# A change to a kernel

A Trainium2 kernel in raw Bass. Each change is traced through the code before it is run; then its result is given, and at the end why.

## The inputs

From the reference program:

~~~python
kernel_name = 'mk_gnn_ffn_d1_gnn_r8_b538a9'
_drawn_inputs = setup_inputs
def setup_inputs(seed: int=0):
    np.random.seed(seed)
    _w = jnp.asarray
    def _rec_inputs():
        import jax
        import jax.numpy as jnp
        _gk = jax.random.key(seed)
        x = -6.415e-05 + 1 * jax.random.normal(jax.random.fold_in(_gk, 1), (2500, 512), jnp.float32)
        src = jax.random.randint(jax.random.fold_in(_gk, 2), (80000,), 0, 2500, jnp.int32)
        dst = jax.random.randint(jax.random.fold_in(_gk, 3), (80000,), 0, 2500, jnp.int32)
        _o = jnp.argsort(dst, stable=True)
        src = src[_o]
        dst = dst[_o]
        return (x, src, dst)
    x, src, dst = _rec_inputs()
    def _L0_gnn_setup():
        import jax, jax.numpy as jnp
        import numpy as np
        N_NODES = 2500
        key = jax.random.key(seed)
        ks = jax.random.split(key, 6)
        d = 512
        E = 80000
        x = jax.random.normal(ks[0], (N_NODES, d), dtype=jnp.float32)
        edge_index = jax.random.randint(ks[1], (2, E), 0, N_NODES, dtype=jnp.int64)
        s = 1.0 / np.sqrt(d)
        W1 = jax.random.uniform(ks[2], (d, d), jnp.float32, -s, s)
        b1 = jax.random.uniform(ks[3], (d,), jnp.float32, -s, s)
        W2 = jax.random.uniform(ks[4], (d, d), jnp.float32, -s, s)
        b2 = jax.random.uniform(ks[5], (d,), jnp.float32, -s, s)
        return {'x': x, 'edge_index': edge_index, 'W1': W1, 'b1': b1, 'W2': W2, 'b2': b2}
    _L0_gnn_all = _L0_gnn_setup()
    _L0_gnn_in = {k: v for k, v in _L0_gnn_all.items() if k in ('W1', 'b1', 'W2', 'b2')}
    del _L0_gnn_all
    def _L0_ffn_setup():
        import jax, jax.numpy as jnp
        import numpy as np
        B, L, D, H, E, K = (8, 1024, 512, 256, 8, 2)
        SCALE = 0.02
        key = jax.random.key(seed)
        ks = jax.random.split(key, 6)
        return {'x': jax.random.normal(ks[0], (B, L, D), dtype=jnp.float32), 'Wg': jax.random.normal(ks[1], (D, E), dtype=jnp.float32) * SCALE, 'W1': jax.random.normal(ks[2], (E, D, H), dtype=jnp.float32) * SCALE, 'b1': jax.random.normal(ks[3], (E, H), dtype=jnp.float32) * SCALE, 'W2': jax.random.normal(ks[4], (E, H, D), dtype=jnp.float32) * SCALE, 'b2': jax.random.normal(ks[5], (E, D), dtype=jnp.float32) * SCALE}
    _L0_ffn_all = _L0_ffn_setup()
    _L0_ffn_in = {k: v for k, v in _L0_ffn_all.items() if k in ('Wg', 'W1', 'b1', 'W2', 'b2')}
    del _L0_ffn_all
    return {'x': x, 'src': src, 'dst': dst, 'L0_gnn_W1': _L0_gnn_in['W1'], 'L0_gnn_b1': _L0_gnn_in['b1'], 'L0_gnn_W2': _L0_gnn_in['W2'], 'L0_gnn_b2': _L0_gnn_in['b2'], 'L0_ffn_Wg': _L0_ffn_in['Wg'], 'L0_ffn_W1': _L0_ffn_in['W1'], 'L0_ffn_b1': _L0_ffn_in['b1'], 'L0_ffn_W2': _L0_ffn_in['W2'], 'L0_ffn_b2': _L0_ffn_in['b2']}
def setup_inputs(seed=0):
    import zlib
    import numpy as np
    out = dict(_drawn_inputs(seed))
    spreads = {}
    factors = {'L0_gnn_b1': 8.0, 'L0_gnn_b2': 3.601, 'L0_ffn_b1': 36.336, 'L0_ffn_b2': 6.562}
    for name, (base, spread) in spreads.items():
        noise = np.random.default_rng([zlib.crc32(name.encode()), seed]).standard_normal(out[name].shape)
        drawn = base * np.exp(spread * noise) if base else spread * noise
        out[name] = jnp.asarray(drawn.astype(out[name].dtype))
    for name, factor in factors.items():
        out[name] = (out[name] * factor).astype(out[name].dtype)
    return out
~~~

## The kernel

This version passes the check below. Parts that the changes do not touch are left out, as marked.

~~~python
from contextlib import ExitStack
import concourse.bass as bass
from concourse import mybir
F32 = mybir.dt.float32
F32R = mybir.dt.float32r
F16 = mybir.dt.float16
BF16 = mybir.dt.bfloat16
I32 = mybir.dt.int32
U32 = mybir.dt.uint32
ALU = mybir.AluOpType
ACT = mybir.ActivationFunctionType
AX = mybir.AxisListType
N, D, E = 2500, 512, 80000
P = 125
T = N // P
KC = D // 128
CH = 128
NCH = E // CH
CPP = NCH // P
W = 20
NW = N // W
# ... lines 22 to 31 stand in the diff
RING = 4
NE, H, HC = 8, 256, 2
B = 256
NB = (2 * N + NE * (B - 1)) // B
# ... lines 36 to 38 left out
PAD = 512
SCALE = 32768.0
XB = 3
RAWS = 3
# ... lines 43 to 54 stand in the diff
    with ctx:
        def sem(name):
# ... lines 57 to 63 stand in the diff
        counts_d = nc.dram_tensor("counts_d", [2, 128, T, N], BF16).ap()
        keep = allocator(ctx)
        eps_t = keep("eps_t", [128, 1], F32)
        table_t = keep("table_t", [1, 1], F32)
        ident = keep("ident", [128, 128], F32)
        ones = keep("ones", [P, 1], F32)
        flag_i = keep("flag_i", [1, 1], I32)
        range_row = keep("range_row", [1, 2 * NW + 1], I32)
        iota_e = keep("iota_e", [P, NE], F32)
        Wg_sb = keep("Wg_sb", [128, KC, NE], F32)
# ... lines 74 to 76 left out
        graph = ExitStack()
        sb = allocator(graph)
        z_hi = sb("z_hi", [P, T, D], F16)
# ... lines 80 to 87 stand in the diff
        gen_counts = gb("gen_counts", [128, 2, T, W], BF16)
# ... lines 89 to 95 stand in the diff
        last_hi, last_lo = (allocator(closing)(n, [128, KC, GN], F32R) for n in ("last_hi", "last_lo"))
        closing.close()
        hot_key = sb("hot_key", [128, RING, SL, MH], F16)
        hot_lo = sb("hot_lo", [128, RING, SL, 128], F16)
        b1_col = sb("b1_col", [128, KC], F32)
        w1_scale = sb("w1_scale", [128, KC], F32)
        b2_row = sb("b2_row", [P, D], F32)
        key_w = sb("key_w", [128, NW, SL, 2], F16)
        lo_w = sb("lo_w", [128, NW, SL, 2], F16)
        iota_key = sb("iota_key", [128, MH], F16)
        iota_lo = sb("iota_lo", [128, 128], F16)
        win_base = sb("win_base", [128, 2, NW], F32)
        self_row = sb("self_row", [128, 255], F16)
        self_cols = sb("self_cols", [128, MW], F16)
        early = ExitStack()
        sb = allocator(early)
        x_in = sb("x_in", [P, 2 * HALF, D], F32)
        first_use = ExitStack()
        W1_size = allocator(first_use)("W1_size", [128, KC, D], F32)
        first_use.close()
        W2_raw = sb("W2_raw", [128, KC, D], F32)
        W1_sb = sb("W1_sb", [128, KC, D], F32)
        W1_most = sb("W1_most", [128, D], F32)
        w1_most = sb("w1_most", [128, KC], F32)
        w1_inverse = sb("w1_inverse", [128, KC], F32)
        xn = sb("xn", [P, 3, D], F32)
        xT = sb("xT", [128, 2, KC * P], F32)
        z = sb("z", [P, ZF, D], F32)
        stat1 = sb("stat1", [P, T, 6], F32)
        mv1 = sb("mv1", [P, T, 2], F32)
        std1 = sb("std1", [P, T], F32)
        rstd1 = sb("rstd1", [P, T], F32)
        shift1 = sb("shift1", [P, T], F32)
# ... lines 129 to 136 stand in the diff
        chunk_up = sb("chunk_up", [NW, NCH], F32)
# ... lines 138 to 149 stand in the diff
        W2_hi, W2_lo = (sb(n, [128, KC, D], F32R) for n in ("W2_hi", "W2_lo"))
        gate_x = sb("gate_x", [128, 4, KC * P], F32)
        h1 = sb("h1", [128, KC, GN], F32)
        h1_hi = sb("h1_hi", [128, KC, GN], F32R)
        h1_lo = sb("h1_lo", [128, KC, GN], F32R)
        x_res = sb("x_res", [P, 4, D], F32)
        x2 = sb("x2", [P, 4, D], F32)
        xt = sb("xt", [P, 4, D], F32)
# ... lines 158 to 161 left out
        sb = allocator(ffn)
        w_raw = sb("w_raw", [128, RAWS, 2, KC * H], F32)
        w1_hi, w1_lo, w2_hi, w2_lo = [], [], [], []
        for e in range(NE):
            if e == NE - 1:
                spread = ExitStack()
                at_row = allocator(spread)("at_row", [P, 2 * T, 128], F16)
                at_tile = allocator(spread)("at_tile", [P, 2 * T, NT], F16)
                spread.close()
            for name, tensors, shape in (("w1_hi", w1_hi, [128, KC, H]), ("w1_lo", w1_lo, [128, KC, H]),
                                         ("w2_hi", w2_hi, [128, HC, D]), ("w2_lo", w2_lo, [128, HC, D])):
                tensors.append(sb(f"{name}_{e}", shape, F32R))
        eb1_col = sb("eb1_col", [128, NE * HC], F32)
        token_i = sb("token_i", [128, NT], I32)
        expert_i = sb("expert_i", [1, NB], I32)
# ... lines 177 to 196 left out
        sb = allocator(route)
        before = sb("before", [P, P], F16)
# ... lines 199 to 211 left out
        dest_tile16 = sb("dest_tile16", [P, 2 * T, 2], F16)
        dest_row = sb("dest_row", [P, 2 * T, 2], F16)
        iota_128 = sb("iota_128", [P, 128], F16)
        iota_nt = sb("iota_nt", [P, NT], F16)
        iota_n = sb("iota_n", [P, 2, T, 2], F16)
# ... lines 217 to 221 left out
        sb = allocator(work)
        xg = sb("xg", [128, XB, 2, D], F32)
        x_now = sb("x_now", [128, 2, D], F32)
        xT_hi, xT_lo = (sb(n, [128, KC, B], F32R) for n in ("xT_hi", "xT_lo"))
        b2_now = sb("b2_now", [128, 2, D], F32)
        parts = ExitStack()
        token_part = allocator(parts)("token_part", [P, 2 * T, 2, NT], F16)
# ... lines 229 to 231 left out
        y = sb("y", [128, 2, 2, D], F32)
        work.close()
        ffn.close()
        psum = ctx.enter_context(nc.psum_tensor("psum", [128, 8, 512], F32))
        WIN, AGG, SM = 0, 2, 6
# ... lines 237 to 243 stand in the diff
            "hot_ready win_done counts_ready counts_final agg_main agg_done relu_ready h1_hi_ready h1_split "
            "mlp2_done x2_ready std2_ready xt_ready res_in_a res_in_b res_in_c res_in_d res_sum x2_out_a x2_out_b x2_out_c x2_out_d xt_turned xt_T_ready gate_done "
            "gate_taken top_ready topi_ready dve_step act_step pool_step "
# ... lines 247 to 250 left out
        S = {n: sem(n) for n in names}
# ... lines 252 to 262 left out
            def step(ins):
                ins.then_inc(s, 1)
                count[0] += 1
                eng.wait_ge(s, count[0])
            return step
        def counted(t):
            return WG * max(t - FLAG_AT, 0) // (T - 1 - FLAG_AT)
        def load_half(eng, n):
            for cut in CUTS:
                eng.dma_start(x_in[cut, HALF * (n % 2):HALF * (n % 2 + 1)], x_tiles[cut, HALF * n:HALF * (n + 1)]).then_inc(x_in_sems[n], 16)
        @block.sync
        def _(sp):
            for cut in CUTS:
                sp.dma_start(dst_i[cut], dst.rearrange("(p e) -> p e", p=P)[cut]).then_inc(S["dst_in"], 16)
            for cut in CUTS:
                sp.dma_start(src_i[cut], src.rearrange("(p e) -> p e", p=P)[cut]).then_inc(S["src_in"], 16)
# ... lines 279 to 289 stand in the diff
            row = CPP * CH
            for n, ahead in enumerate((1, FULL)):
                sp.dma_start(dst_next[0:P - 1, n], dst[ahead:ahead + (P - 1) * row].rearrange("(p e) -> p e", e=row))\
# ... lines 293 to 298 stand in the diff
            sp.dma_start(range_d[:, 2 * NW:], flag_i[:]).then_inc(S["range_out"], 16)
            sp.wait_ge(S["range_out"], 16)
            sp.dma_start(range_row[:, 2 * NW:], range_d[:, 2 * NW:]).then_inc(S["range_in"], 16)
            sp.wait_ge(S["range_in"], 16)
            flag = sp.value_load(range_row[0:1, 2 * NW:], min_val=0, max_val=1)
            with sp.If(flag > 0):
                sp.wait_ge(S["bounds_ready"], 1)
                sp.dma_start(range_d[0, 0:2 * NW].rearrange("(w a) -> w a", a=2), span_i[:]).then_inc(S["bounds_out"], 16)
                sp.wait_ge(S["bounds_out"], 16)
                sp.dma_start(range_row[:, 0:2 * NW], range_d[:, 0:2 * NW]).then_inc(S["bounds_in"], 16)
                sp.wait_ge(S["bounds_in"], 16)
                sp.sem_inc(S["gen_stored"], 1)
                with sp.Fori(0, NW) as w:
                    sp.wait_ge(S["gen_split"], w + 1)
                    for n in range(2):
                        sp.dma_start(counts_d[n, :, :, bass.ds(w * W, W)], gen_counts[:, n]).then_inc(S["gen_saved"], 16)
                    sp.wait_ge(S["gen_saved"], (w + 1) * 32)
                    sp.sem_inc(S["gen_stored"], 1)
            def store(g, q):
# ... lines 318 to 320 left out
                for cut in CUTS:
                    sp.dma_start(out[rows, :][cut], x2[cut, q]).then_inc(x2_out[q], 16)
                    sp.dma_start(xt_d[rows, :][cut], xt[cut, q]).then_inc(x2_out[q], 16)
            def load_residual(g, q):
                for cut in CUTS:
                    sp.dma_start(x_res[cut, q], x[(4 * g + q) * P:(4 * g + q + 1) * P, :][cut]).then_inc(res_in[q], 16)
# ... lines 327 to 373 left out
            sp.dma_start(eb1_col[:], eb1.rearrange("e (k p) -> p (e k)", p=128), allow_slow_non_contiguous=True).then_inc(S["eb_in"], 16)
            def load_bias(k):
# ... lines 376 to 379 left out
                sp.dma_start(b2_now[:, k % 2], eb2[bass.ds(expert, 1), :].broadcast_to([128, D])).then_inc(b2_in[k % 2], 16)
# ... lines 381 to 404 left out
        def _(pool):
            step = stepper(pool, S["pool_step"])
            small = dict(allow_small_or_imprecise_dtypes=True)
            pool.memset(dst_next[:, 0], N)
            pool.memset(dst_next[:, 1], -1).then_inc(S["next_blank"], 1)
            pool.memset(ones[:], 1.0)
            pool.iota(chunk_up[:], pattern=[[1, NCH]], base=1, channel_multiplier=0, **small)
# ... lines 412 to 420 stand in the diff
            pool.memset(lo_w[:], -1.0)
            pool.memset(self_row[:], 0.0)
            step(pool.memset(self_cols[:], 0.0))
            pool.affine_select(out=ident[:], in_=ident[:], compare_op=ALU.not_equal, fill=1.0, base=0,
                               pattern=[[-1, 128]], channel_multiplier=1)
            pool.affine_select(out=self_row[:], in_=self_row[:], compare_op=ALU.not_equal, fill=1.0, base=127,
                               pattern=[[-1, 255]], channel_multiplier=1000)
            cols = self_cols[:].rearrange("p (w h) -> p w h", w=W)
            pool.affine_select(out=cols, in_=cols, compare_op=ALU.not_equal, fill=1.0, base=0,
                               pattern=[[1, W], [-1, T]], channel_multiplier=0)
            pool.iota(gen_iota[:], pattern=[[1, MW]], base=0, channel_multiplier=0, **small)
            pool.iota(iota_key[:], pattern=[[1, MH]], base=0, channel_multiplier=0, **small)
            pool.iota(iota_lo[:], pattern=[[1, 128]], base=0, channel_multiplier=0, **small)
            pool.iota(win_base[:], pattern=[[MH, 2], [MW, NW]], base=0, channel_multiplier=0, **small).then_inc(S["tables"], 1)
            def low_parts(a, b):
                for t in range(a, b):
# ... lines 437 to 450 stand in the diff
            ins.then_inc(S["w_split"], 1)
            def split_low(e):
                pool.wait_ge(S["w_hi_ready"], e + 1)
                pool.tensor_tensor(w1_lo[e][:], w_raw[:, e % RAWS, 0].rearrange("p (k h) -> p k h", k=KC), w1_hi[e][:].bitcast(F32), ALU.subtract)
                pool.tensor_tensor(w2_lo[e][:], w_raw[:, e % RAWS, 1].rearrange("p (k h) -> p k h", k=HC), w2_hi[e][:].bitcast(F32), ALU.subtract)\
                    .then_inc(S["w_lo_ready"], 1)
            pool.wait_ge(S["small_in"], 48)
            for g in range(G):
                for m in range(KC if g < G - 1 else 0):
                    pool.wait_ge(S["h1_hi_ready"], 4 * g + m + 1)
                    pool.tensor_tensor(h1_lo[:, m], h1[:, m], h1_hi[:, m].bitcast(F32), ALU.subtract).then_inc(S["h1_split"], 1)
                for q in range(4):
                    pool.wait_ge(res_in[q], 32 * (g + 1))
                    pool.tensor_tensor(x_res[:, q], x_res[:, q], b2_row[:], ALU.add).then_inc(S["res_sum"], 1)
            for e in range(RAWS):
                split_low(e)
            pool.iota(iota_128[:], pattern=[[1, 128]], base=0, channel_multiplier=0, **small)
            pool.iota(iota_nt[:], pattern=[[1, NT]], base=0, channel_multiplier=0, **small)
            pool.iota(iota_n[:], pattern=[[0, 2], [1, T], [0, 2]], base=0, channel_multiplier=0, **small)
            pool.iota(iota_p[:], pattern=[[0, 1]], base=1, channel_multiplier=1, **small)
            pool.iota(lane[:].rearrange("p (k i) -> p k i", i=4), pattern=[[0, NT // 4], [128, 4]], base=N + 1, channel_multiplier=1, **small)
            pool.iota(landed_before[:].rearrange("p (k two) -> p k two", two=2), pattern=[[32, (NB + 1) // 2], [0, 2]], base=0,
                      channel_multiplier=0, **small)
            pool.iota(iota_k[:], pattern=[[1, NB]], base=0, channel_multiplier=0, **small)
# ... lines 475 to 477 left out
            pool.affine_select(out=before[:], in_=before[:], compare_op=ALU.is_gt, fill=0.0, base=0,
                               pattern=[[1, P]], channel_multiplier=-1)
            pool.affine_select(out=goes_on[:], in_=goes_on[:], compare_op=ALU.is_gt, fill=0.0, base=0,
                               pattern=[[0, NE], [1, T]], channel_multiplier=0).then_inc(S["route_tables"], 1)
            def gather(k):
                if k >= XB:
                    pool.wait_ge(S["x_now_ready"], k - XB + 1)
                for i in range(2):
                    pool.indirect_dma_start(out=xg[:, k % XB, i], out_offset=None, in_=xt_d[:, :],
                                            in_offset=bass.IndirectOffsetOnAxis(ap=token_i[:, 2 * k + i:2 * k + i + 1], axis=0)).then_inc(xg_in[k % XB], 16)
            def add_rows(k):
                pool.wait_ge(S["rows_free"], k + 1)
                for i in range(2):
                    pool.wait_ge(S["y_scaled"], 2 * k + i + 1)
                    pool.indirect_dma_start(out=out[:, :], in_=y[:, k % 2, i], in_offset=None,
                                            out_offset=bass.IndirectOffsetOnAxis(ap=target_i[:, 2 * k + i:2 * k + i + 1], axis=0),
                                            compute_op=ALU.add).then_inc(y_out[k % 2], 16)
            pool.wait_ge(S["x2_landed"], 1)
            pool.wait_ge(S["tokens_ready"], 1)
            for k in range(XB):
                gather(k)
            for k in range(NB):
                if k == 0:
                    pool.wait_ge(S["targets_ready"], 1)
                if k + XB <= NB:
                    gather(k + XB)
                add_rows(k)
        @block.scalar
        def _(act):
            step = stepper(act, S["act_step"])
# ... lines 508 to 519 stand in the diff
                act.activation(std1[:, a:end], mv1[:, a:end, 1], ACT.Sqrt, bias=eps_t[0:P, 0:1]).then_inc(S["std_ready"], 1)
            def normal_rows(t):
                act.wait_ge(S["rstd_ready"], [t < end for _, end in BATCHES].index(True) + 1)
                if t >= 3:
# ... lines 524 to 526 left out
            def normal_columns(t):
                act.wait_ge(S["xn_turned"], t + 1)
                if t >= 2:
                    act.wait_ge(S["z_done"], t - 1)
                act.activation(xT[:, t % 2], psum[:, SM + t % 2, 0:KC * P], ACT.Copy).then_inc(S["xn_T_ready"], 1)
# ... lines 532 to 537 left out
            def take_counts(w):
                act.wait_ge(S["win_done"], w + 1)
# ... lines 540 to 542 left out
                act.activation(counts[:, it % 2, :, place:place + W], psum[:, WIN + w % 2, 0:MW].rearrange("p (w h) -> p h w", w=W),
                               ACT.Copy).then_inc(S["counts_ready"], 1)
            def std2(g, q):
                act.wait_ge(S["x2_ready"], 4 * g + q + 1)
                act.activation(ln2[:, q % 2, 8:9], ln2[:, q % 2, 7:8], ACT.Sqrt, bias=eps_t[0:P, 0:1]).then_inc(S["std2_ready"], 1)
            def gate_rows(g, q):
                n = 4 * g + q
                bank = WIN + q % 2 if g == G - 1 else SM if q == 2 else SM + 1
# ... lines 551 to 554 left out
            def relu(g, m):
# ... lines 556 to 561 left out
                act.activation(h1[:, m], psum[:, AGG + m, 0:GN], ACT.Relu, bias=b1_col[:, m:m + 1], scale=w1_scale[:, m:m + 1])\
# ... lines 563 to 572 left out
                act.activation(w2_hi[e][:], w_raw[:, e % RAWS, 1].rearrange("p (k h) -> p k h", k=HC), ACT.Copy).then_inc(S["w_hi_ready"], 1)
            def split_high(e):
                split_high_up(e)
                split_high_down(e)
# ... lines 577 to 584 stand in the diff
                        roots(b)
                if t + 2 < T:
                    normal_rows(t + 2)
                if t + 1 < T:
                    normal_columns(t + 1)
# ... lines 590 to 593 left out
            act.wait_ge(S["small_in"], 48)
            for it in range(1, G + 1):
# ... lines 596 to 601 left out
                for j in range(WG):
# ... lines 603 to 608 left out
                    for at, back, q in ((2, 1, 3), (6, 0, 0), (12, 0, 1), (17, 0, 2)):
                        if j == at and 0 <= g - back:
# ... lines 611 to 657 left out
            for k in range(NB):
                expert = act.value_load(expert_i[0:1, k:k + 1], min_val=0, max_val=NE - 1)
                for m in range(HC):
# ... lines 661 to 665 left out
                    for half in (he_hi[:, m], he[:, m]):
                        ins = act.activation(half, psum[:, 2 + m, 0:B], ACT.Gelu, bias=eb1_col[:, bass.ds(expert * HC + m, 1)])
# ... lines 668 to 674 left out
                    act.wait_ge(taken, k + 2)
                    act.activation(y[:, k % 2, i], y[:, k % 2, i], ACT.Copy, scale=slot_score[:, 2 * k + i:2 * k + i + 1])\
                       .then_inc(S["y_scaled"], 1)
# ... lines 678 to 698 stand in the diff
                    dve.wait_ge(x_in_sems[t // HALF], 32)
                    ins = dve.bn_stats(stat1[:, t], x_in[:, t % (2 * HALF)])
                step(ins)
# ... lines 702 to 704 left out
            def scales(b):
# ... lines 706 to 708 left out
                dve.scalar_tensor_tensor(shift1[:, a:end], mv1[:, a:end, 0], -1.0, rstd1[:, a:end], ALU.mult, ALU.mult)\
                   .then_inc(S["rstd_ready"], 1)
            def weight_scale():
                dve.wait_ge(S["w1_turned"], 1)
                step(dve.tensor_reduce(w1_most[:], psum[:, WIN].rearrange("p (m k) -> p m k", m=KC), AX.X, ALU.max))
                step(dve.tensor_scalar(w1_most[:], w1_most[:], LEAST, MOST_W, ALU.max, ALU.min))
                step(dve.tensor_scalar(w1_scale[:].bitcast(I32), w1_most[:].bitcast(I32), EXPONENT, None, ALU.bitwise_and))
                dve.tensor_scalar(w1_inverse[:].bitcast(I32), w1_scale[:].bitcast(I32), -1, 254 << 23, ALU.mult, ALU.add)\
                   .then_inc(S["w1_inverse_ready"], 1)
            def scale_weights():
                dve.wait_ge(S["w1_spread"], 1)
# ... lines 720 to 761 stand in the diff
            dve.wait_ge(S["tables"], 2)
            dve.wait_ge(S["rows_turned"], SL)
            for k in range(SL):
                take_rows(k)
            dve.wait_ge(S["rows_used"], SL)
            dve.wait_ge(S["range_in"], 16)
            flag = dve.value_load(range_row[0:1, 2 * NW:], min_val=0, max_val=1)
            with dve.If(flag > 0):
                bounds = stepper(dve, S["bounds_step"])
                bounds(dve.tensor_scalar(hit[:, 0], spans_b[:, 0], win_hi[:, 1:2], None, ALU.is_le))
                bounds(dve.scalar_tensor_tensor(hit[:, 0], spans_b[:, 1], win_lo[:, 0:1], hit[:, 0], ALU.is_ge, ALU.mult))
                for n, places in enumerate((chunk_down, chunk_up)):
                    bounds(dve.tensor_tensor(hit[:, 1], hit[:, 0], places[:], ALU.mult))
                    bounds(dve.tensor_reduce(whole[:, n:n + 1], hit[:, 1], AX.X, ALU.max))
                bounds(dve.tensor_scalar(whole[:, 0:1], whole[:, 0:1], -1.0, float(NCH), ALU.mult, ALU.add))
                bounds(dve.tensor_copy(span_i[:, 0:1], whole[:, 0:1]))
                dve.scalar_tensor_tensor(span_i[:, 1:2], whole[:, 0:1], 1.0, whole[:, 1:2], ALU.add, ALU.max)\
                   .then_inc(S["bounds_ready"], 1)
                dve.wait_ge(S["bounds_in"], 16)
                dve.memset(key_all[:], FAR)
                dve.memset(lo_all[:], -1.0).then_inc(S["gen_cleared"], 1)
                dve.wait_ge(S["gen_cleared"], 1)
                dve.wait_ge(S["gen_turned"], 1)
                for n, (table, j) in enumerate((table, j) for table in (key_all, lo_all) for j in range(CPP)):
                    place = table[:, 0:NCH].rearrange("p (c j) -> p j c", j=CPP)[:, j]
                    dve.tensor_copy(place, psum[:, TURNED[1 + n // 4], 128 * (n % 4):128 * (n % 4) + P]).then_inc(S["gen_taken"], 1)
                dve.wait_ge(S["gen_taken"], 2 * CPP)
                visit = dve.alloc_register("dve_visit")
                dve.reg_mov(visit, 0)
                with dve.Fori(0, NW) as w:
# ... lines 792 to 806 left out
                    dve.tensor_tensor(gen_counts[:, 1], window_sum, gen_counts[:, 0], ALU.subtract).then_inc(S["gen_split"], 1)
                dve.wait_ge(S["gen_stored"], NW + 1)
            def one_hots(w):
                if w >= RING:
                    dve.wait_ge(S["win_done"], w - RING + 1)
# ... lines 812 to 828 left out
            def residual_end(g, q):
# ... lines 830 to 834 left out
                dve.tensor_scalar(xt[:, q], x2[:, q], ln2[:, q % 2, 6:7], ln2[:, q % 2, 9:10],
                                  ALU.subtract, ALU.mult).then_inc(S["xt_ready"], 1)
# ... lines 837 to 865 left out
            for m in range(KC):
                dve.wait_ge(S["h1_hi_ready"], 4 * (G - 1) + m + 1)
                dve.tensor_tensor(last_lo[:, m], h1[:, m], last_hi[:, m].bitcast(F32), ALU.subtract).then_inc(S["h1_split"], 1)
# ... lines 869 to 894 left out
            dve.tensor_tensor(either[:], chosen[:, 0], chosen[:, 1], ALU.add).then_inc(S["chosen_ready"], 1)
# ... lines 896 to 949 left out
            dve.tensor_scalar(token_i[:], token_f[:], 1.0, 0.0, ALU.subtract, ALU.max).then_inc(S["tokens_ready"], 1)
# ... lines 951 to 970 left out
            def turned_low(k):
                for i in range(2):
                    dve.wait_ge(S["xT_hi_ready"], 2 * k + i + 1)
                    part = slice(i * 128, (i + 1) * 128)
                    dve.tensor_tensor(xT_lo[:, :, part], psum[:, i].rearrange("p (c n) -> p c n", c=KC),
                                      xT_hi[:, :, part].bitcast(F32), ALU.subtract).then_inc(S["xT_ready"], 1)
# ... lines 977 to 986 left out
            for k in range(NB):
                for m in range(HC):
# ... lines 989 to 991 left out
                    dve.tensor_tensor(he_lo[:, m], he[:, m], he_hi[:, m].bitcast(F32), ALU.subtract).then_inc(S["he_ready"], 1)
# ... lines 993 to 998 left out
                for i, taken in enumerate((S["y0_taken"], S["y1_taken"])):
                    dve.wait_ge(S["down_done"], 2 * k + i + 1)
                    dve.tensor_tensor(y[:, k % 2, i], psum[:, 4 + i], b2_now[:, k % 2], ALU.add).then_inc(taken, 1)
        @block.tensor
        def _(pe):
            mm = pe.matmul
            pe.wait_ge(S["tables"], 2)
            pe.wait_ge(S["w1_most_ready"], 1)
            for m in range(KC):
                ins = pe.transpose(psum[:, WIN, m * 128:(m + 1) * 128], W1_most[:, m * 128:(m + 1) * 128], ident[:])
            ins.then_inc(S["w1_turned"], 1)
            pe.wait_ge(S["w1_inverse_ready"], 1)
            for m in range(KC):
                ins = pe.transpose(psum[:, WIN + 1, m * 128:(m + 1) * 128], w1_inverse[:, m:m + 1].broadcast_to([128, 128]), ident[:])
            ins.then_inc(S["w1_spread"], 1)
            def turn_normal(t):
# ... lines 1015 to 1017 left out
                for c in range(KC):
                    ins = pe.transpose(psum[:, SM + t % 2, c * P:(c + 1) * P], xn[:, t % 3, c * 128:(c + 1) * 128], ident[0:P, 0:P])
                ins.then_inc(S["xn_turned"], 1)
            def first_layer(t):
                pe.wait_ge(S["xn_T_ready"], t + 1)
                if t == 0:
                    pe.wait_ge(S["w1_scaled"], 1)
                if t >= 2:
                    pe.wait_ge(S["z_ready"], t - 1)
                for k in range(KC):
                    ins = mm(psum[0:P, AGG + t % 2], xT[:, t % 2, k * P:(k + 1) * P], W1_sb[:, k], start=(k == 0), stop=(k == KC - 1))
                ins.then_inc(S["z_done"], 1)
            def flaw_sum():
# ... lines 1031 to 1057 stand in the diff
                pe.reg_mov(visit, 0)
                bank = psum[:, WIN, 0:MW]
                pe.wait_ge(S["bounds_in"], 16)
                with pe.Fori(0, NW) as w:
                    start = pe.value_load(range_row[0:1, bass.ds(w * 2, 1)], min_val=0, max_val=NCH)
                    end = pe.value_load(range_row[0:1, bass.ds(w * 2 + 1, 1)], min_val=1, max_val=NCH + 1)
                    pe.wait_ge(S["gen_stored"], w + 1)
                    mm(bank, self_row[:, bass.ds(w * -1 + 127, 128)], self_cols[:], start=True, stop=False)
                    with pe.Fori(start, end) as c:
                        n = pe.snap(visit, min_val=0, max_val=NW * NCH)
                        pe.wait_ge(S["gen_ready"], n + 1)
                        mm(bank, gen_lo[:], gen_key[:], start=False, stop=False).then_inc(S["gen_free"], 1)
                        pe.reg_add(visit, visit, 1)
                    mm(psum[0:127, WIN, 0:MW], self_row[:, 128:255], self_cols[:], start=False, stop=True)\
                      .then_inc(S["gen_win"], 1)
            def window(w):
                if w >= 2:
                    pe.wait_ge(S["counts_ready"], w - 1)
# ... lines 1076 to 1085 stand in the diff
                    if g == 0:
                        pe.wait_ge(S["z_ready"], T)
                        pe.wait_ge(S["rows_used"], SL)
                if g == 0:
                    pe.wait_ge(S["z_lo_ready"], t + 1)
                for n, half in enumerate((z_hi, z_lo)):
                    for c in range(KC):
                        if t == 0 and n == 0 and g >= 1:
                            pe.wait_ge(S["relu_ready"], 4 * (g - 1) + c + 1)
                        ins = mm(psum[:, AGG + c, 0:GN], half[:, t, c * 128:(c + 1) * 128], counts[0:P, g % 2, t],
                                 start=(t == 0 and n == 0), stop=(t == T - 1 and n == 1))
                if t == T - 1:
                    ins.then_inc(S["agg_main"], 1)
                    with pe.If(flag > 0):
                        pe.wait_ge(S["rest_in"], 16 * (g + 1))
                        for rest in range(T):
                            for half in (z_hi, z_lo):
                                for c in range(KC):
                                    mm(psum[:, AGG + c, 0:GN], half[:, rest, c * 128:(c + 1) * 128], counts[0:P, g % 2, rest],
                                       start=False, stop=(rest == T - 1 and half is z_lo), skip_group_check=True)
                    mm(psum[0:127, AGG + KC - 1, 0:MW], self_row[:, 128:255], self_cols[:], start=False, stop=True,
                       skip_group_check=True).then_inc(S["agg_done"], 1)
            def mlp2(g, q):
                last = g == G - 1
                bank = AGG + q if last else SM + q % 2
# ... lines 1111 to 1159 left out
            pe.wait_ge(S["small_in"], 48)
# ... lines 1161 to 1193 left out
            mm(psum[0:P, 1, 0:T * NE], ones16[:], choices, start=True, stop=True).then_inc(S["ranked"], 1)
# ... lines 1195 to 1268 left out
~~~

## The check

Each version is built for the chip and then run in the instruction-level simulator with its race detector on. The run must end, and the outputs must be finite and agree with the reference within bounds. A version can fail by a data race, a semaphore race, a deadlock, NaN or inf, wrong values, a read of memory that it has not written, or a refusal by the build. The simulator fills memory that was never written with NaN and refuses most reads of bytes that still belong to an earlier tile.

## Change 1, to the kernel above

~~~diff
--- before.py
+++ after.py
@@ -22,10 +22,11 @@
 MW = W * T
 HW = W // 2
 MH = MW // 2
-KS = 4
+KS = 3
 SL = 2 * KS
 FULL = 255
-ROWS = 640
+SLOTS = KS * CH
+REAL = SLOTS - HW
 G = 5
 GN = N // G
 WG = NW // G
@@ -43,12 +44,12 @@
 HALF = T // 4
 BATCHES = ((0, 2), (2, 5), (5, 10), (10, 15), (15, 20))
 ZF = 4
-FLAWS_AT, ROWS_AT, FLAG_AT = 5, 7, 8
+ROWS_AT, FLAG_AT = 6, 8
 CUTS = (slice(0, 112), slice(112, P))
 FAR = -1.0e4
 EPS = 1e-5
 ROUND = 12582912.0
-EXPONENT = 255 << 23
+EXPONENT, MAGNITUDE = 255 << 23, (1 << 31) - 1
 LEAST, MOST_W = 2.0 ** -100, 2.0 ** 100
 def gnn_moe(nc, x, src, dst, gW1, gb1, gW2, gb2, Wg, eW1, eb1, eW2, eb2, out):
     ctx = ExitStack()
@@ -57,7 +58,7 @@
             return ctx.enter_context(nc.semaphore(name))
         def allocator(stack):
             return lambda name, shape, dt: stack.enter_context(nc.sbuf_tensor(name, shape, dt))
-        edge_rows = nc.dram_tensor("edge_rows", [ROWS, 2 * CH], F32).ap()
+        edge_pairs = nc.dram_tensor("edge_pairs", [E + SLOTS, 2], F32).ap()
         spans_d = nc.dram_tensor("spans_d", [2, NCH], F32).ap()
         xt_d = nc.dram_tensor("xt_d", [N, D], F32).ap()
         range_d = nc.dram_tensor("range_d", [1, 2 * NW + 1], I32).ap()
@@ -80,8 +81,8 @@
         z_lo = sb("z_lo", [P, T, D], F16)
         general = ExitStack()
         gb = allocator(general)
-        key_all = gb("key_all", [128, ROWS], F32)
-        lo_all = gb("lo_all", [128, ROWS], F32)
+        key_all = gb("key_all", [128, NCH + 1], F32)
+        lo_all = gb("lo_all", [128, NCH + 1], F32)
         gen_iota = gb("gen_iota", [128, MW], F16)
         gen_key = gb("gen_key", [128, MW], F16)
         gen_lo = gb("gen_lo", [128, 128], F16)
@@ -89,7 +90,7 @@
         general.close()
         counts = sb("counts", [128, 2, T, GN], BF16)
         gather = ExitStack()
-        slot_rows = allocator(gather)("slot_rows", [NW, SL, 2 * CH], F32)
+        slot_rows = allocator(gather)("slot_rows", [NW, 2, SLOTS, 2], F32)
         dst_next = allocator(gather)("dst_next", [P, 2, CPP * CH], I32)
         gather.close()
         closing = ExitStack()
@@ -129,8 +130,12 @@
         dst_i = sb("dst_i", [P, CPP * CH], I32)
         src_i = sb("src_i", [P, CPP * CH], I32)
         edge_a = sb("edge_a", [P, CPP, CH], F32)
-        edge_rows_sb = sb("edge_rows_sb", [P, CPP, 2, CH], F32)
-        pad_rows = sb("pad_rows", [ROWS - NCH, 2 * CH], F32)
+        pairs_sb = sb("pairs_sb", [P, CPP * CH, 2], F32)
+        pad_pairs = sb("pad_pairs", [1, SLOTS, 2], F32)
+        self_pairs = sb("self_pairs", [NW, 2, HW, 2], F32)
+        bound_rows = sb("bound_rows", [NW, 2, CH], I32)
+        key_end = sb("key_end", [NW, 2], F32)
+        within = sb("within", [NW, 2], F32)
         spans = sb("spans", [P, 2, CPP], F32)
         spans_b = sb("spans_b", [NW, 2, NCH], F32)
         hit = sb("hit", [NW, 2, NCH], F32)
@@ -138,12 +143,12 @@
         chunk_down = sb("chunk_down", [NW, NCH], F32)
         win_lo = sb("win_lo", [NW, 2], F32)
         win_hi = sb("win_hi", [NW, 2], F32)
-        first, last = (sb(n, [NW, 2], F32) for n in ("first", "last"))
+        first = sb("first", [NW, 2], F32)
         whole = sb("whole", [NW, 2], F32)
         span_i = sb("span_i", [NW, 2], I32)
         flaw = sb("flaw", [P, 5], F32)
-        slot_iota = sb("slot_iota", [NW, KS], F32)
-        slot_i = sb("slot_i", [NW, 2, KS], I32)
+        chunk_i = sb("chunk_i", [NW, 2], I32)
+        start_i = sb("start_i", [NW, 2], I32)
         early.close()
         late = ExitStack()
         sb = allocator(late)
@@ -237,7 +242,7 @@
         TURNED = (WIN, WIN + 1, AGG + 2, AGG + 3)
         names = (
             "dst_in src_in next_blank next_in x_in_a x_in_b x_in_c x_in_d w1_in w2_in small_in tables spans_ready keys_ready "
-            "spans_out spans_in rows_out idx_ready gathered rows_turned rows_used w1_size_ready w1_most_ready w1_turned w1_inverse_ready w1_spread w1_scaled "
+            "spans_out spans_in rows_out chunks_known bounds_gathered starts_known selfs_ready gathered rows_turned rows_used w1_most_ready w1_turned w1_inverse_ready w1_spread w1_scaled "
             "stats_ready std_ready rstd_ready xn_ready xn_turned xn_T_ready z_done z_hi_ready z_ready z_lo_ready "
             "w2_hi_ready w_split flaws_ready flaws_done range_ready range_out range_in bounds_step bounds_ready bounds_out bounds_in "
             "gen_cleared gen_turned gen_taken gen_free gen_ready gen_win gen_half gen_split gen_stored gen_saved counts_in rest_in "
@@ -279,11 +284,7 @@
             sp.wait_ge(S["spans_ready"], 1)
             sp.dma_start(spans_d.rearrange("a (p c) -> p a c", p=P), spans[:]).then_inc(S["spans_out"], 16)
             sp.wait_ge(S["tables"], 1)
-            sp.dma_start(edge_rows[NCH:ROWS, :], pad_rows[:]).then_inc(S["rows_out"], 16)
-            sp.wait_ge(S["keys_ready"], 1)
-            for cut in CUTS:
-                sp.dma_start(edge_rows[0:NCH, :].rearrange("(p c) e -> p (c e)", p=P)[cut],
-                             edge_rows_sb[cut].rearrange("p c a e -> p (c a e)")).then_inc(S["rows_out"], 16)
+            sp.dma_start(edge_pairs[E:E + SLOTS, :].rearrange("(o e) a -> o e a", o=1), pad_pairs[:]).then_inc(S["rows_out"], 16)
             sp.wait_ge(S["spans_out"], 16)
             sp.dma_start(spans_b[:], spans_d.rearrange("(o a) c -> o a c", o=1).broadcast_to([NW, 2, NCH])).then_inc(S["spans_in"], 16)
             sp.wait_ge(S["next_blank"], 1)
@@ -293,6 +294,13 @@
                   .then_inc(S["next_in"], 16)
                 sp.dma_start(dst_next[P - 1:P, n, 0:row - ahead], dst[ahead + (P - 1) * row:E].rearrange("(o e) -> o e", o=1))\
                   .then_inc(S["next_in"], 16)
+            sp.wait_ge(S["keys_ready"], 1)
+            for cut in CUTS:
+                sp.dma_start(edge_pairs[0:E, :].rearrange("(p e) a -> p (e a)", p=P)[cut],
+                             pairs_sb[cut].rearrange("p e a -> p (e a)")).then_inc(S["rows_out"], 16)
+            sp.dma_start(Wg_sb[:], Wg.rearrange("(k p) e -> p k e", p=128)).then_inc(S["small_in"], 16)
+            sp.dma_start(b1_col[:], gb1.rearrange("(k p) -> p k", p=128), allow_slow_non_contiguous=True).then_inc(S["small_in"], 16)
+            sp.dma_start(b2_row[:], gb2.rearrange("(o n) -> o n", o=1).broadcast_to([P, D])).then_inc(S["small_in"], 16)
             sp.wait_ge(S["xn_ready"], HALF)
             load_half(sp, 2)
             sp.wait_ge(S["range_ready"], 2)
@@ -412,9 +420,11 @@
             pool.iota(chunk_down[:], pattern=[[-1, NCH]], base=NCH, channel_multiplier=0, **small)
             pool.iota(win_lo[:], pattern=[[HW, 2]], base=0, channel_multiplier=W, **small)
             pool.iota(win_hi[:], pattern=[[HW, 2]], base=HW - 1, channel_multiplier=W, **small)
-            pool.iota(slot_iota[:], pattern=[[1, KS]], base=0, channel_multiplier=0, **small)
-            pool.memset(pad_rows[:, 0:CH], FAR)
-            pool.memset(pad_rows[:, CH:2 * CH], -1.0).then_inc(S["tables"], 1)
+            pool.iota(key_end[:], pattern=[[MH, 2]], base=MH, channel_multiplier=MW, **small)
+            pool.iota(self_pairs[:, :, :, 0], pattern=[[MH + HW, 2], [T + 1, HW]], base=0, channel_multiplier=MW, **small)
+            pool.iota(self_pairs[:, :, :, 1], pattern=[[0, 2], [0, HW]], base=0, channel_multiplier=1, **small)
+            pool.memset(pad_pairs[:, :, 0], FAR)
+            pool.memset(pad_pairs[:, :, 1], -1.0).then_inc(S["tables"], 1)
             pool.memset(ident[:], 0.0)
             pool.memset(eps_t[:], EPS)
             pool.iota(iota_e[:], pattern=[[1, NE]], base=0, channel_multiplier=0, **small)
@@ -437,14 +447,19 @@
                     pool.wait_ge(S["z_ready"], t + 1)
                     pool.wait_ge(S["z_hi_ready"], t + 1)
                     pool.tensor_tensor(z_lo[:, t], z[:, t % ZF], z_hi[:, t], ALU.subtract).then_inc(S["z_lo_ready"], 1)
-            low_parts(0, 3)
-            pool.wait_ge(S["idx_ready"], 1)
+            low_parts(0, 2)
+            pool.wait_ge(S["chunks_known"], 1)
+            for a in range(2):
+                pool.indirect_dma_start(out=bound_rows[:, a], out_offset=None, in_=dst.rearrange("(c e) -> c e", e=CH),
+                                        in_offset=bass.IndirectOffsetOnAxis(ap=chunk_i[:, a:a + 1], axis=0),
+                                        bounds_check=NCH - 1).then_inc(S["bounds_gathered"], 16)
+            low_parts(2, 4)
+            pool.wait_ge(S["starts_known"], 1)
             pool.wait_ge(S["rows_out"], 48)
-            for k in range(SL):
-                pool.indirect_dma_start(out=slot_rows[:, k], out_offset=None, in_=edge_rows[:, :],
-                                        in_offset=bass.IndirectOffsetOnAxis(ap=slot_i[:, k // KS, k % KS:k % KS + 1], axis=0),
-                                        bounds_check=ROWS - 1).then_inc(S["gathered"], 16)
-            low_parts(3, T)
+            for a in range(2):
+                pool.indirect_dma_start(out=slot_rows[:, a].rearrange("w e a -> w (e a)"), out_offset=None, in_=edge_pairs[:, :],
+                                        in_offset=bass.IndirectOffsetOnAxis(ap=start_i[:, a:a + 1], axis=0)).then_inc(S["gathered"], 16)
+            low_parts(4, T)
             for k in range(KC):
                 pool.wait_ge(S["w2_hi_ready"], k + 1)
                 ins = pool.tensor_tensor(W2_lo[:, k], W2_raw[:, k], W2_hi[:, k].bitcast(F32), ALU.subtract)
@@ -508,12 +523,8 @@
             act.dma_start(W1_sb[:], gW1.rearrange("(k p) n -> p k n", p=128)).then_inc(S["w1_in"], 16)
             for n in range(2):
                 load_half(act, n)
-            act.dma_start(Wg_sb[:], Wg.rearrange("(k p) e -> p k e", p=128)).then_inc(S["small_in"], 16)
-            act.dma_start(b1_col[:], gb1.rearrange("(k p) -> p k", p=128), allow_slow_non_contiguous=True).then_inc(S["small_in"], 16)
-            act.dma_start(b2_row[:], gb2.rearrange("(o n) -> o n", o=1).broadcast_to([P, D])).then_inc(S["small_in"], 16)
-            act.wait_ge(S["w1_in"], 16)
-            act.activation(W1_size[:], W1_sb[:], ACT.Abs).then_inc(S["w1_size_ready"], 1)
             act.wait_ge(S["tables"], 2)
+            act.activation(table_t[:], eps_t[0:1, 0:1], ACT.Sqrt)
             def roots(b):
                 a, end = BATCHES[b]
                 act.wait_ge(S["stats_ready"], b + 1)
@@ -577,8 +588,8 @@
             roots(0)
             normal_rows(0)
             normal_rows(1)
+            normal_columns(0)
             roots(1)
-            normal_columns(0)
             for t in range(T):
                 for b in (2, 3, 4):
                     if t + 4 == BATCHES[b][0]:
@@ -678,21 +689,24 @@
         @block.vector
         def _(dve):
             step = stepper(dve, S["dve_step"])
-            key_part, lo_part = edge_rows_sb[:, :, 0], edge_rows_sb[:, :, 1]
+            key_part, lo_part = pairs_sb[:, :, 0], pairs_sb[:, :, 1]
             dve.wait_ge(S["dst_in"], 32)
             dst_v = dst_i[:].rearrange("p (c e) -> p c e", c=CPP)
-            src_v = src_i[:].rearrange("p (c e) -> p c e", c=CPP)
             dve.tensor_reduce(spans[:, 0], dst_v, AX.X, ALU.min)
             dve.tensor_reduce(spans[:, 1], dst_v, AX.X, ALU.max).then_inc(S["spans_ready"], 1)
-            dve.wait_ge(S["w1_size_ready"], 1)
+            dve.wait_ge(S["w1_in"], 16)
+            step(dve.tensor_scalar(W1_size[:].bitcast(I32), W1_sb[:].bitcast(I32), MAGNITUDE, None, ALU.bitwise_and))
             step(dve.tensor_tensor(W1_most[:], W1_size[:, 0], W1_size[:, 1], ALU.max))
             step(dve.tensor_tensor(W1_most[:], W1_most[:], W1_size[:, 2], ALU.max))
             dve.tensor_tensor(W1_most[:], W1_most[:], W1_size[:, 3], ALU.max).then_inc(S["w1_most_ready"], 1)
-            dve.wait_ge(S["src_in"], 32)
-            step(dve.tensor_scalar(lo_part, src_v, 1.0 / T, 0.5 / T - 0.5, ALU.mult, ALU.add))
-            step(dve.tensor_scalar(lo_part, lo_part, ROUND, ROUND, ALU.add, ALU.subtract))
-            step(dve.scalar_tensor_tensor(edge_a[:], lo_part, -float(T), src_v, ALU.mult, ALU.add))
-            dve.scalar_tensor_tensor(key_part, dst_v, float(T), edge_a[:], ALU.mult, ALU.add).then_inc(S["keys_ready"], 1)
+            def edge_sources():
+                dve.wait_ge(S["src_in"], 32)
+                step(dve.tensor_scalar(lo_part, src_i[:], 1.0 / T, 0.5 / T - 0.5, ALU.mult, ALU.add))
+                step(dve.tensor_scalar(lo_part, lo_part, ROUND, ROUND, ALU.add, ALU.subtract))
+            def edge_keys():
+                step(dve.scalar_tensor_tensor(edge_a[:].rearrange("p c e -> p (c e)"), lo_part, -float(T), src_i[:], ALU.mult, ALU.add))
+                dve.scalar_tensor_tensor(key_part, dst_i[:], float(T), edge_a[:].rearrange("p c e -> p (c e)"), ALU.mult, ALU.add)\
+                   .then_inc(S["keys_ready"], 1)
             def statistics(b):
                 a, end = BATCHES[b]
                 for t in range(a, end):
@@ -720,42 +734,52 @@
                 for k in range(KC):
                     ins = dve.tensor_tensor(W1_sb[:, k], W1_sb[:, k], psum[:, WIN + 1], ALU.mult)
                 ins.then_inc(S["w1_scaled"], 1)
-            def find_windows():
+            def find_chunks():
                 dve.wait_ge(S["tables"], 1)
                 dve.wait_ge(S["spans_in"], 16)
                 for a in range(2):
                     step(dve.tensor_scalar(hit[:, a], spans_b[:, 1], win_lo[:, a:a + 1], None, ALU.is_lt, ALU.add,
                                            accum_out=first[:, a:a + 1]))
-                for a in range(2):
-                    ins = dve.tensor_scalar(slot_i[:, a], slot_iota[:], first[:, a:a + 1], None, ALU.add)
-                ins.then_inc(S["idx_ready"], 1)
-                for a in range(2):
-                    step(dve.tensor_scalar(hit[:, a], spans_b[:, 0], win_hi[:, a:a + 1], None, ALU.is_le, ALU.add,
-                                           accum_out=last[:, a:a + 1]))
-                step(dve.scalar_tensor_tensor(flaw[:, 0:2], first[:], float(KS), last[:], ALU.add, ALU.is_lt))
+                step(dve.tensor_scalar(first[:], first[:], NCH - 1.0, None, ALU.min))
+                dve.tensor_copy(chunk_i[:], first[:]).then_inc(S["chunks_known"], 1)
+            def compare_edges():
                 dve.wait_ge(S["next_in"], 64)
                 for n, op in enumerate((ALU.is_gt, ALU.is_equal)):
                     step(dve.tensor_tensor(edge_a[:].rearrange("p c e -> p (c e)"), dst_i[:], dst_next[:, n], op))
                     step(dve.tensor_reduce(flaw[:, n + 2:n + 3], edge_a[:], AX.XY, ALU.max))
+            def find_starts():
+                dve.wait_ge(S["bounds_gathered"], 32)
+                for a in range(2):
+                    step(dve.tensor_scalar(hit[:, a, 0:CH], bound_rows[:, a], win_lo[:, a:a + 1], None, ALU.is_lt, ALU.add,
+                                           accum_out=within[:, a:a + 1]))
+                dve.scalar_tensor_tensor(start_i[:], first[:], float(CH), within[:], ALU.mult, ALU.add).then_inc(S["starts_known"], 1)
+            def close_rows():
+                dve.wait_ge(S["gathered"], 32)
+                step(dve.tensor_tensor(flaw[:, 0:2], slot_rows[:, :, REAL, 0], key_end[:], ALU.is_lt))
+                dve.tensor_copy(slot_rows[:, :, REAL:SLOTS], self_pairs[:]).then_inc(S["selfs_ready"], 1)
                 step(dve.tensor_reduce(flaw[:, 4:5], flaw[:, 0:4], AX.X, ALU.add))
                 dve.tensor_copy(flaw[:, 0:1], flaw[:, 4:5]).then_inc(S["flaws_ready"], 1)
             def take_rows(k):
-                at = 256 * (k % 2)
-                keys = psum[:, TURNED[k // 2], at:at + NW].rearrange("p (w o) -> p w o", o=1)
-                lows = psum[:, TURNED[k // 2], at + 128:at + 128 + NW].rearrange("p (w o) -> p w o", o=1)
+                keys, lows = (psum[:, TURNED[(2 * k + v) // 4], 128 * ((2 * k + v) % 4):128 * ((2 * k + v) % 4) + NW].rearrange("p (w o) -> p w o", o=1)
+                              for v in range(2))
                 base = win_base[:, k // KS].rearrange("p (w o) -> p w o", o=1)
                 dve.tensor_tensor(key_w[:, :, k], keys.broadcast_to([128, NW, 2]), base.broadcast_to([128, NW, 2]), ALU.subtract)
                 dve.tensor_copy(lo_w[:, :, k], lows.broadcast_to([128, NW, 2])).then_inc(S["rows_used"], 1)
+            edge_sources()
+            weight_scale()
             statistics(0)
-            weight_scale()
             scales(0)
             scale_weights()
             statistics(1)
             scales(1)
+            edge_keys()
             statistics(2)
             scales(2)
-            find_windows()
+            find_chunks()
+            compare_edges()
+            find_starts()
             statistics(3)
+            close_rows()
             dve.wait_ge(S["flaws_done"], 1)
             dve.tensor_scalar(flag_i[:], psum[0:1, WIN, 510:511], 1.0, None, ALU.min).then_inc(S["range_ready"], 2)
             scales(3)
@@ -1031,27 +1055,27 @@
                 pe.wait_ge(S["flaws_ready"], 1)
                 mm(psum[0:1, WIN, 510:511], flaw[:, 0:1], ones[:], start=True, stop=True).then_inc(S["flaws_done"], 1)
             def turn_rows():
-                pe.wait_ge(S["gathered"], 16 * SL)
+                pe.wait_ge(S["selfs_ready"], 1)
                 pe.wait_ge(S["range_ready"], 1)
                 for k in range(SL):
-                    at = 256 * (k % 2)
-                    pe.transpose(psum[:, TURNED[k // 2], at:at + NW], slot_rows[:, k, 0:CH], ident[0:NW, 0:NW])
-                    pe.transpose(psum[:, TURNED[k // 2], at + 128:at + 128 + NW], slot_rows[:, k, CH:2 * CH], ident[0:NW, 0:NW])\
-                      .then_inc(S["rows_turned"], 1)
+                    for v in range(2):
+                        n = 2 * k + v
+                        ins = pe.transpose(psum[:, TURNED[n // 4], 128 * (n % 4):128 * (n % 4) + NW],
+                                           slot_rows[:, k // KS, CH * (k % KS):CH * (k % KS + 1), v], ident[0:NW, 0:NW])
+                    ins.then_inc(S["rows_turned"], 1)
             turn_normal(0)
             for t in range(FLAG_AT + 1):
                 turn_normal(t + 1)
                 first_layer(t)
-                if t == FLAWS_AT:
+                if t == ROWS_AT:
                     flaw_sum()
-                if t == ROWS_AT:
                     turn_rows()
             pe.wait_ge(S["range_in"], 16)
             flag = pe.value_load(range_row[0:1, 2 * NW:], min_val=0, max_val=1)
             with pe.If(flag > 0):
                 pe.wait_ge(S["rows_used"], SL)
                 for n, (v, j) in enumerate((v, j) for v in range(2) for j in range(CPP)):
-                    ins = pe.transpose(psum[:, TURNED[1 + n // 4], 128 * (n % 4):128 * (n % 4) + P], edge_rows_sb[:, j, v], ident[0:P, 0:P])
+                    ins = pe.transpose(psum[:, TURNED[1 + n // 4], 128 * (n % 4):128 * (n % 4) + P], pairs_sb[:, j * CH:(j + 1) * CH, v], ident[0:P, 0:P])
                 ins.then_inc(S["gen_turned"], 1)
                 pe.sem_inc(S["gen_free"], 1)
                 visit = pe.alloc_register("pe_visit")
@@ -1076,10 +1100,9 @@
                 pe.wait_ge(S["hot_ready"], w + 1)
                 for k in range(SL):
                     a = k // KS
-                    mm(psum[:, WIN + w % 2, a * MH:(a + 1) * MH], hot_lo[:, w % RING, k], hot_key[:, w % RING, k],
-                       start=(k == 0), stop=False)
-                mm(psum[:, WIN + w % 2, 0:MW:T + 1], self_row[:, 127 - w:255 - w], self_cols[:, 0:MW:T + 1],
-                   start=False, stop=True).then_inc(S["win_done"], 1)
+                    ins = mm(psum[:, WIN + w % 2, a * MH:(a + 1) * MH], hot_lo[:, w % RING, k], hot_key[:, w % RING, k],
+                       start=(k == 0), stop=(k == SL - 1))
+                ins.then_inc(S["win_done"], 1)
             def sums_tile(g, t):
                 if t == 0:
                     pe.wait_ge(S["counts_final"], g + 1)
~~~

### Trace

1. The hunks in order.
   - `KS` 4→3, so `SL` = 6. `SLOTS` = 384, `REAL` = 374.
   - `FLAWS_AT` goes, `ROWS_AT` = 6, and `MAGNITUDE` is new.
   - DRAM `edge_pairs` [80384, 2] replaces `edge_rows`. `key_all`/`lo_all` are 626 wide. `slot_rows` becomes [125, 2, 384, 2].
   - New early tensors: `pairs_sb`, `pad_pairs`, `self_pairs`, `bound_rows`, `key_end`, `within`, `chunk_i`, `start_i`.
   - Semaphores: `idx_ready` and `w1_size_ready` go; `chunks_known`, `bounds_gathered`, `starts_known`, `selfs_ready` come.
   - Sync: pad store, later pair store, small loads moved here. Pool: new iotas and two gather rounds.
   - Scalar: Abs removed, table warm-up added. Vector: reordered, new window search. Tensor: new transposes, and the self matmul leaves `window`.

2. Handshakes. `rows_out`: one pad DMA plus two cuts = 48, which matches Pool's wait. `bounds_gathered`: 2×16 = 32. `gathered`: 32. `small_in`: three loads = 48. `rows_turned` gets one increment per k, six in all, and `rows_used` six. Each meets its wait.

3. Can the new order deadlock? Pool: `low_parts(0, 2)` needs z tiles 0 and 1, hence `scales(0)`, which precedes `find_chunks` on Vector. `low_parts(2, 4)` needs batch (2,5), hence `scales(1)`, also earlier. `find_starts` waits for the first gather, which waits only for these. `statistics(3)` reads the third x half, which Sync loads after `xn_ready` 5, hence `statistics(2)` at most, which is also earlier. `keys_ready` comes after `scales(1)`, so Sync gets past it. The tensor engine at t=6 waits for `selfs_ready`, after turning tile 7, which needs `scales(2)`, before `close_rows`. No cycle.

4. Index ranges. `first` is at most 625, clamped to 624. `within` is at most 128, so the start is at most 624·128+128 = 80000. Then 384 pairs end at 80384, exactly the table's rows. Each destination partition takes 768 contiguous floats from an index row of 2 floats; the Trainium skill does not say how a destination longer than the row is lowered, so some risk stays.

5. Self edges. For w, half 1, i: key is 400w + 210 + 21i, and (10+i)·20 + (10+i) gives the same offset. The low part is w. These match `key_part`/`lo_part` for src = dst = 20w+10+i. If a half holds more than 374 edges, entry `REAL` has a key below `key_end` and raises the flaw before `self_pairs` overwrites it; `step` separates the two. The values fit.

6. `MAGNITUDE` as an immediate is not exact in fp32. The Trainium skill's page on DVE scalar operands states that in raw-bit mode an immediate is a raw 32-bit pattern, so the mask is exact in a bitwise op.

7. PSUM. n = 2k+v runs 0..11, so `TURNED[0..2]`, columns up to 384+125 = 509. The flaw sits at column 510 of `WIN`, and `turn_rows` waits for `range_ready` after Vector reads it. In `window`, k=0 starts the bank; k=3 first writes columns 200..399 with clear bits and overwrites, k=4 and 5 add. Correct.

8. The shrunken tensors share addresses with others, so their bytes are added up. `MW` = 400, `MH` = 200, `GN` = 500. After `gather.close()`, `closing` allocates `last_hi` and `last_lo`, each 4·500·4 = 8000 bytes, and closes. Then `hot_key`, `hot_lo`, `b1_col`, `w1_scale`, `b2_row` are allocated from the same offset.
   - Before: `hot_key` = 4·8·200·2 = 12800, `hot_lo` = 4·8·128·2 = 8192; sum 20992. The 16000 bytes of `last_*` lay inside.
   - After: `hot_key` = 4·6·200·2 = 9600, `hot_lo` = 4·6·128·2 = 6144; sum 15744. The last 256 bytes of `last_lo` now go past it.

9. Which tensors lie there? Without padding, `b1_col` at 15744, 16 bytes; `w1_scale` at 15760; `b2_row` from 15776, 2048 bytes. So `last_lo[:, 3, 436:500]` lies over both columns and, without padding, the first 224 bytes (56 floats) of `b2_row`. With 32- or 64-byte padding, `b2_row` still starts at 15808 or 15872, below 16000. Only 128-byte padding would put it at 16000 exactly. The gather tensors, 6144 + 5120 = 11264 bytes, stay inside the hot area.

10. Is the overwrite of `b1_col`/`w1_scale` ordered? Their last reader is the relu activation for m=3 of the last group. Vector writes `last_lo[:, 3]` after `dve.wait_ge(S["h1_hi_ready"], 4 * (G - 1) + m + 1)`, value 20, on the same chain. By the printed names this closes.

11. Is the overwrite of `b2_row` ordered? The readers are on Pool: `pool.tensor_tensor(x_res[:, q], x_res[:, q], b2_row[:], ALU.add)`, for g=4 and q=0..3, behind `res_in[q]` ≥ 160. The writer is on Vector: `dve.tensor_tensor(last_lo[:, m], ...)` at m=3, whose printed wait is only on `h1_hi_ready`. That count comes from Scalar after the last aggregation, a chain independent of the last group's residual loads. For g=4 Pool does no h1 subtraction (`KC if g < G - 1 else 0`), so that handshake is absent.

12. Could `res_sum` order them through Vector? The consumer of sums 17..20 is the last group's `residual`, which needs the second layer's result, which itself needs `h1_split` from this very `last_lo` write. So that wait falls after the write. Earlier `residual` calls cover at most sum 16. Vector lines 837–865 are left out; before this change no reason existed for a wait there. On the printed lines, Pool's last reads of `b2_row` and Vector's write are unordered. Where Pool is late, up to 56 columns also take the low part of h1 instead of b2.

13. Other places. `hot_key`'s ring is overwritten by `last_*` as before. The removed Abs leaves `W1_size` written and read on Vector, with `step` between; `w1_most_ready` still follows its last read. `key_all` at 626 covers the end bound `NCH + 1`.

14. Forecast: the strongest finding is the 256-byte overrun of `last_lo` into `b2_row`, with Pool's last-group residual adds racing Vector's last-group subtraction. It ends as a data race; wrong values are second, and a refusal over the long gather rows is a smaller possibility.

Verdict before the run: it fails with a data race (chance of passing: 20 in 100).

### Result

The version failed with a data race.

~~~text
RaceCondition: Single-core race (core 0)
WRITE(last_lo) without proper synchronization with prior op READ(b2_row) which is Pool instruction #93, but this WRITE is only synchronized with Pool instructions through #89.
Prior Instruction I-1289 :  PL TensorTensor wait:S[res_in_c]>=160 out=[dt.float32@x_res_set+1024:[[2048, 125], [1, 512]]] in=[dt.float32@x_res_set+1024:[[2048, 125], [1, 512]], dt.float32@b2_row_set:[[512, 125], [1, 512]]] op=AluOpType.add  update:S[res_sum]++1
Current Instruction I-4512 : DVE TensorTensor wait:S[h1_hi_ready]>=20 out=[dt.float32r@last_lo_set+1500:[[2000, 128], [1, 500]]] in=[dt.float32@h1_set+1500:[[2000, 128], [1, 500]], dt.float32@last_hi_set+1500:[[2000, 128], [1, 500]]] op=AluOpType.subtract  update:S[h1_split]++1
~~~

## Trying a fix

Step 11 found this fault: Pool's residual add reads b2_row behind res_in_c >= 160, while Vector writes last_lo+1500, the m = 3 slice, behind h1_hi_ready >= 20. The repair must keep live b2_row outside last_lo; iota_lo, 256 bytes, can fill the gap without a cross-engine wait.

~~~diff
--- before.py
+++ after.py
@@ -99,4 +99,5 @@
         hot_key = sb("hot_key", [128, RING, SL, MH], F16)
         hot_lo = sb("hot_lo", [128, RING, SL, 128], F16)
+        iota_lo = sb("iota_lo", [128, 128], F16)
         b1_col = sb("b1_col", [128, KC], F32)
         w1_scale = sb("w1_scale", [128, KC], F32)
@@ -105,5 +106,4 @@
         lo_w = sb("lo_w", [128, NW, SL, 2], F16)
         iota_key = sb("iota_key", [128, MH], F16)
-        iota_lo = sb("iota_lo", [128, 128], F16)
         win_base = sb("win_base", [128, 2, NW], F32)
         self_row = sb("self_row", [128, 255], F16)
~~~

The hot tensors and iota_lo now take 15744 + 256 = 16000 bytes, exactly the span of last_hi and last_lo, so b1_col, w1_scale and b2_row lie beyond it. The total and all later addresses stay. The low-part iota is likely read only for windows, all finished before the last relu. Remaining risks are a left-out later reader, an overlay by the later expert tensors, or a second fault hidden by the first, such as the long gather rows. Chance of passing: 80 in 100.

The patched version failed with a data race.

~~~text
RaceCondition: Single-core race (core 0)
WRITE(iota_128) without proper synchronization with prior op READ(x2) that updates x2_out_b to 272, but this WRITE only waited on x2_out_b >= 256. The prior op is SDMA packets on HWDGE queue of SP (qSPDynamicHW) engines 0,1,2,3,4,5,6,7,8,9,10,11,12,13,14,15 (#399 on engine 0).
Prior Instruction I-333 :  SP DMACopy wait:S[xt_ready]>=18 out=[dt.float32@out_x_set+1088000:[[512, 112], [1, 512]]] in=[dt.float32@x2_set+512:[[2048, 112], [1, 512]]] queue=qSPDynamicHW mode=Copy oob_is_err=True cce_op=AluOpType.bypass single_packet=False ant_dge_precooked=True  update:S[x2_out_b]+=16
Current Instruction I-1301 :  PL Iota out=[dt.float16@iota_128_set:[[128, 125], [1, 128]]] pattern=[[1, 128]] base=0 channel_multiplier=0 
~~~

### A second try, on top of the first

The first fault is gone; one it hid now shows. SP's store I-333 reads x2+512 and raises x2_out_b to 272. Pool's I-1301 writes iota_128 with only x2_out_b >= 256 behind it. The store waits for xt_ready >= 18, the last group's second tile. Change 1's KS = 3 set this off: hot_key and hot_lo lose 5248 bytes, key_w and lo_w 2000. Up to padding, every late tensor moved 7248 bytes down, while the route tensors likely kept their addresses. The live x2 thus reached them. A repair can separate them again. Unused space of 7248 bytes ahead of gate_x restores the old places of gate_x through xt; a Pool wait for the stores could depend on left-out lines.

~~~diff
--- before.py
+++ after.py
@@ -154,4 +154,5 @@
         sb = allocator(late)
         W2_hi, W2_lo = (sb(n, [128, KC, D], F32R) for n in ("W2_hi", "W2_lo"))
+        late_gap = sb("late_gap", [128, 1812], F32)
         gate_x = sb("gate_x", [128, 4, KC * P], F32)
         h1 = sb("h1", [128, KC, GN], F32)
~~~

x2 and xt return to the distance from the route tensors that the passing kernel had, up to padding. The early space total does not grow. The new risk is the overlay on early tensors: x_res now lies over the end of z and over dst_i and src_i, whose reads precede the last z tile, and x2 lies over pairs_sb, whose store is awaited before the gathers. W2_hi and W2_lo stay lower than before, so an expert write could still meet them. Chance of passing: 77 in 100.

The patched version passed the check.

The run confirms that both reported races are gone; the patched version was not run on a chip. The patch cures them by placement, with no added wait, and spends 7248 bytes of late space on `late_gap`. That `gate_x` to `xt` needed the whole gap was not shown. The `iota_lo` move was run alone and met the second race; `late_gap` was not run without that move. `W2_hi` and `W2_lo` still lie lower than before the change, guarded only by waits that the left-out lines may hold. That the route tensors kept their addresses was an inference from left-out lines.

## Why change 1 failed

The rule, from the first message: a write must be ordered after earlier reads of the same bytes. Before the change `hot_key` and `hot_lo` took 20992 bytes, more than the 16000 of `last_hi` and `last_lo`, so their size shielded `b2_row` and no wait was needed.

The second message gives the same rule for a DMA's reads: a write over a store's source has to be ordered after that store's reads, here by a wait for the last group's full count. Pool has no such wait before `iota_128`; its wait on `x2_landed` is printed later, before the gathers. Distance had protected `x2`. The graph tensors before it shrank, while the route tensors likely stayed.

The Trainium skill's architecture page calls unsynchronised access to the same memory by independent engines a real hazard: on a chip a late Pool could add h1 residue instead of b2. That timing was not run.

The trace in hindsight. The forecast was right about the first fault. Steps 8 to 12 decided it, from the 256-byte overrun to the unordered pair. They added up bytes only up to the end of `last_lo`. No step followed the shrinkage on to the late tensors, so the race between the store of `x2` and `iota_128` was not foreseen; it showed only once the first was cured.

Step 10 relied on unprinted `h1_hi_ready` increments for the safety of `b1_col` and `w1_scale`. Step 12 rested on left-out lines: `mlp2`, `residual`, and "before this change no reason existed for a wait there". The message confirms its conclusion.

Step 9's padding question is settled as far as needed: the overlap with `b2_row` exists. Step 4's doubt about long gather destinations is settled for the checker only, as the patched version leaves those gathers alone and passes.

To carry over. When a change shrinks tensors laid over a closed allocation that is used again later, add up the bytes up to the old allocation's end. For each tensor newly under it, look for an ordering between its last use and the late write. Then follow the shift to every tensor allocated afterwards, and do the same where a later phase reuses those bytes, with the reads of a DMA store included.
